# A change to a kernel

A Trainium2 kernel in raw Bass. Each change is traced through the code before it is run; then its result is given, and at the end why.

## The kernel

This version passes the check below.

~~~python
from contextlib import ExitStack
import concourse.bass as bass
from concourse import mybir
ALU = mybir.AluOpType
ACT = mybir.ActivationFunctionType
F32 = mybir.dt.float32
F32R = mybir.dt.float32r
I32 = mybir.dt.int32
U32 = mybir.dt.uint32
P = 128
BANK = 512
GROUPS = (4, 3, 3, 3) * 2
DMA = 16
def pair_rows(n_feat, first_row):
    def row(i, j):
        a, b = min(i, j % n_feat), max(i, j % n_feat)
        return first_row + a * n_feat - a * (a + 1) // 2 + b - a - 1
    near = [[row(i, i + 1 + 3 * q + t) for t in range(3)] for i in range(n_feat) for q in range(4)]
    far = [[row(n_feat // 3 * t + r, n_feat // 3 * t + r + 13) for t in range(3)] for r in range(n_feat // 3)]
    return near + far
def dlrm_program(nc, dense, indices, tables, bw0, bb0, bw1, bb1, bw2, bb2,
                 tw0, tb0, tw1, tb1, tw2, tb2, tw3, tb3, tw4, tb4, pair_row, table_ends, out):
    B, n_dense = dense.shape
    n_tab, vocab, emb = tables.shape
    CHUNKS = B // P
    NF = n_tab + 1
    n1, n2, n3, n4 = tw0.shape[1], tw1.shape[1], tw2.shape[1], tw3.shape[1]
    U0, U1 = bw0.shape[1], bw1.shape[1]
    K1, K2, K3 = n1 // P, n2 // P, n3 // P
    NG = len(GROUPS)
    FIRST = [sum(GROUPS[:g]) for g in range(NG)]
    ZS = 16
    ZR = P // ZS
    JA = 14
    PK = NF * (NF - 1) // 2 // 3
    JW = NF + 13
    assert (emb, NF, n1, n2, n3, n4) == (P, 27, 1024, 1024, 512, 256) and sum(GROUPS) == n_tab
    with ExitStack() as ctx:
        def sem(name):
            return ctx.enter_context(nc.semaphore(name))
        place = [(nc.sbuf_base + 31) // 32 * 32]
        def at(name, shape, dt, offset):
            return nc.alloc_sbuf_tensor_at(name, shape, dt, offset=offset)
        def new(name, shape, dt=F32):
            size = 4
            for n in shape[1:]:
                size *= n
            offset = place[0]
            place[0] += (size + 31) // 32 * 32
            return at(name, shape, dt, offset), offset
        def parts(name, shape):
            hi, hi_at = new(name + "_hi", shape, F32R)
            lo, lo_at = new(name + "_lo", shape, F32R)
            return hi, lo, at(name + "_raw", shape, F32, lo_at), hi_at, lo_at
        w1h, w1l, w1raw, _, _ = parts("w1", [PK, 3, n1])
        w2h, w2l, w2raw, _, _ = parts("w2", [P, K1, n2])
        w3h, w3l, w3raw, w3_at, _ = parts("w3", [P, K2, n3])
        w4h, w4l, w4raw, _, _ = parts("w4", [P, K3, n4])
        feat, _ = new("feat", [P, P, NF])
        rh, _ = new("pair_hi", [PK, 3, P], F32R)
        rl, _ = new("pair_lo", [PK, 3, P], F32R)
        rraw = rl[:, :, :].bitcast(F32)
        h1h, h1_at = new("h1_hi", [P, K1, P], F32R)
        h1l, h1l_at = new("h1_lo", [P, K1, P], F32R)
        h2h, h2_at = new("h2_hi", [P, K2, P], F32R)
        h2l, h2l_at = new("h2_lo", [P, K2, P], F32R)
        h3h, h3_at = new("h3_hi", [P, K3, P], F32R)
        h3l, _ = new("h3_lo", [P, K3, P], F32R)
        gat, _ = new("gathered", [P, n_tab, emb])
        zs, zs_at = new("gram", [P, JA, P])
        xpart, _ = new("xpart", [P, n1])
        sums, _ = new("sums", [P, n1])
        sums3, _ = new("sums3", [P, n3])
        b1, _ = new("b1", [P, n2])
        b2, _ = new("b2", [P, n3])
        b3, _ = new("b3", [P, n4])
        w5, _ = new("w5", [P, n4])
        b5, _ = new("b5", [P, 1])
        xT, _ = new("xT", [P, B])
        ident, _ = new("ident", [P, P])
        rows, _ = new("rows", [P, CHUNKS * n_tab], U32)
        prow, _ = new("prow", [PK, 3], U32)
        ends, _ = new("table_ends", [n_tab, 2])
        dotc, _ = new("dotc", [P, 1])
        logit, _ = new("logit", [P, CHUNKS])
        prob, _ = new("prob", [P, CHUNKS])
        assert place[0] <= nc.sbuf_usable_end, place[0] - nc.sbuf_usable_end
        w0h = at("w0_hi", [P, n1], F32R, h1_at)
        w0l = at("w0_lo", [P, n1], F32R, h1l_at)
        w0raw = at("w0_raw", [P, n1], F32, h1l_at)
        b0 = at("b0", [P, n1], F32, h2_at)
        xh = at("x_hi", [P, B], F32R, h2l_at)
        xl = at("x_lo", [P, B], F32R, h2l_at + 4 * B)
        stage2 = at("share_stage", [P, n1], F32, h3_at)
        idx_i = at("idx_i", [n_tab, B], I32, zs_at)
        idx_n = at("idx_n", [n_tab, B], F32, zs_at + 4 * B)
        idx_f = at("idx_f", [n_tab, B], F32, zs_at + 8 * B)
        early = [w3_at]
        def new_early(name, shape, dt=F32):
            size = 4
            for n in shape[1:]:
                size *= n
            early[0] += (size + 31) // 32 * 32
            return at(name, shape, dt, early[0] - (size + 31) // 32 * 32)
        bot0 = new_early("bot0", [P, U0 // P, B])
        bot1 = new_early("bot1", [P, U1 // P, B])
        bw0s = new_early("bw0s", [n_dense, U0])
        bw1s = new_early("bw1s", [P, U0 // P, U1])
        bw2s = new_early("bw2s", [P, U1 // P, emb])
        den = new_early("den", [P, CHUNKS * n_dense])
        denT = new_early("denT", [n_dense, B])
        brow = new_early("brow", [7, P])
        bcol = new_early("bcol", [P, 7])
        assert early[0] <= w3_at + 2 * 4 * K2 * n3
        feat_ps = [ctx.enter_context(nc.psum_tensor(f"feat_ps{i}", [P, BANK], F32)) for i in range(2)]
        gram_ps = [ctx.enter_context(nc.psum_tensor(f"gram_ps{i}", [P, BANK], F32)) for i in range(2)]
        sum_ps = [ctx.enter_context(nc.psum_tensor(f"sum_ps{i}", [P, BANK], F32)) for i in range(2)]
        turn_ps = [ctx.enter_context(nc.psum_tensor(f"turn_ps{i}", [P, BANK], F32)) for i in range(2)]
        early_ps = [sum_ps[0], sum_ps[1], gram_ps[0], gram_ps[1]]
        share_ps = [gram_ps if c == 1 else sum_ps for c in range(CHUNKS)]
        GRAM = NF * (JW + 1) * P
        gram_dram = nc.dram_tensor("gram_dram", (CHUNKS * GRAM,), F32, kind="Internal").ap()
        xpart_dram = nc.dram_tensor("xpart_dram", ((CHUNKS - 1) * P * n1,), F32, kind="Internal").ap()
        idx_in, den_in, bias_in = sem("idx_in"), sem("den_in"), sem("bias_in")
        bw0_in, bot_w_in = sem("bw0_in"), sem("bot_w_in")
        prow_in, b0_in, tail_in = sem("prow_in"), sem("b0_in"), sem("tail_in")
        w0_in, w4_in = sem("w0_in"), sem("w4_in")
        w1_in = [sem(f"w1_in{i}") for i in range(3)]
        w2_in = [sem(f"w2_in{i}") for i in range(K1 // 2)]
        w3_in = [sem(f"w3_in{i}") for i in range(K2 // 2)]
        w_hi, w_lo = sem("w_hi"), sem("w_lo")
        ident_step, ident_ready = sem("ident_step"), sem("ident_ready")
        chain = sem("vector_chain")
        late_rows = sem("late_rows_ready")
        early_turned, bcol_ready = sem("early_turned"), sem("bcol_ready")
        bot_full = sem("bot_full")
        bot_act, bot_dve = sem("bot_read_scalar"), sem("bot_read_vector")
        x_hi, x_raw, x_lo = sem("x_hi_ready"), sem("x_ready"), sem("x_lo_ready")
        xp_full = sem("xp_full")
        xp_stored = [sem(f"xp_stored{i}") for i in range(2)]
        xp_loaded = sem("xp_loaded")
        loaded = [sem(f"group_loaded{g}") for g in range(NG)]
        turned = sem("features_turned")
        feat_x, feat_even, feat_odd = sem("feat_x"), sem("feat_even"), sem("feat_odd")
        gram_done = sem("gram_done")
        gram_even, gram_odd = sem("gram_even"), sem("gram_odd")
        gram_stored, pair_loaded = sem("gram_stored"), sem("pair_loaded")
        pair_hi, pair_lo = sem("pair_hi_ready"), sem("pair_lo_ready")
        sum_full = [sem(f"sum_full{i}") for i in range(2)]
        third_full, fourth_full = sem("third_full"), sem("fourth_full")
        sum_read = [sem(f"sum_read{i}") for i in range(2)]
        third_read, fourth_read = sem("third_read"), sem("fourth_read")
        turn_full = [sem(f"turn_full{i}") for i in range(2)]
        turn_hi = [sem(f"turn_hi{i}") for i in range(2)]
        turn_lo = [sem(f"turn_lo{i}") for i in range(2)]
        dot_done, logit_done, prob_done, out_done = (
            sem("dot_done"), sem("logit_done"), sem("prob_done"), sem("out_done"))
        W0, W1, W2, W3, W4 = 0, 1, 4, 4 + K1, 4 + K1 + K2 // 2
        piece = [(w0h[:, :], w0l[:, :], w0raw[:, :], w0_in)]
        piece += [(w1h[:, t, :], w1l[:, t, :], w1raw[:, t, :], w1_in[t]) for t in range(3)]
        piece += [(w2h[:, k, :], w2l[:, k, :], w2raw[:, k, :], w2_in[k // 2]) for k in range(K1)]
        piece += [(w3h[:, k:k + 2, :], w3l[:, k:k + 2, :], w3raw[:, k:k + 2, :], w3_in[k // 2]) for k in range(0, K2, 2)]
        piece += [(w4h[:, :, :], w4l[:, :, :], w4raw[:, :, :], w4_in)]
        block = ctx.enter_context(nc.Block())
        @block.gpsimd
        def _(pool):
            pool.memset(ident[:, :], 0.0).then_inc(ident_step, 1)
            pool.wait_ge(ident_step, 1)
            pool.affine_select(out=ident[:, :], in_=ident[:, :], compare_op=ALU.not_equal, fill=1.0,
                               base=0, pattern=[[-1, P]], channel_multiplier=1).then_inc(ident_ready, 1)
            pool.wait_ge(prow_in, DMA)
            for t in range(3):
                pool.indirect_dma_start(
                    out=w1raw[:, t, :], out_offset=None, in_=tw0,
                    in_offset=bass.IndirectOffsetOnAxis(ap=prow[:, t:t + 1], axis=0),
                ).then_inc(w1_in[t], DMA)
            pool.wait_ge(turn_lo[0], 1)
            all_rows = tables.rearrange("t v e -> (t v) e")
            for c in range(CHUNKS):
                if c == 1:
                    pool.wait_ge(late_rows, 1)
                for g, size in enumerate(GROUPS):
                    if c > 0:
                        pool.wait_ge(turned, NG * (c - 1) + g + 1)
                    for k in range(FIRST[g], FIRST[g] + size):
                        col = c * n_tab + k
                        pool.indirect_dma_start(
                            out=gat[:, k, :], out_offset=None, in_=all_rows,
                            in_offset=bass.IndirectOffsetOnAxis(ap=rows[:, col:col + 1], axis=0),
                        ).then_inc(loaded[g], DMA)
        @block.sync
        def _(sp):
            sp.dma_start(idx_i[:, :], indices).then_inc(idx_in, DMA)
            sp.dma_start(ends[:, :], table_ends).then_inc(idx_in, DMA)
            sp.dma_start(prow[:, :], pair_row).then_inc(prow_in, DMA)
            sp.dma_start(den[:, :], dense.rearrange("(p c) k -> p (c k)", c=CHUNKS)).then_inc(den_in, DMA)
            sp.dma_start(bw0s[:, :], bw0).then_inc(bw0_in, DMA)
            sp.dma_start(brow[0:4, :], bb0.rearrange("(m p) -> m p", p=P)).then_inc(bias_in, DMA)
            sp.dma_start(brow[4:6, :], bb1.rearrange("(m p) -> m p", p=P)).then_inc(bias_in, DMA)
            sp.dma_start(brow[6:7, :], bb2.rearrange("(m p) -> m p", p=P)).then_inc(bias_in, DMA)
            sp.dma_start(bw1s[:, :, :], bw1.rearrange("(k p) n -> p k n", p=P)).then_inc(bot_w_in, DMA)
            sp.dma_start(bw2s[:, :, :], bw2.rearrange("(k p) n -> p k n", p=P)).then_inc(bot_w_in, DMA)
            sp.dma_start(w0raw[:, :], tw0[0:P, :]).then_inc(w0_in, DMA)
            sp.dma_start(b0[:, :], tb0.partition_broadcast(P)).then_inc(b0_in, DMA)
            w2_rows = tw1.rearrange("(k p) n -> p k n", p=P)
            w3_rows = tw2.rearrange("(k p) n -> p k n", p=P)
            def behind(g):
                sp.wait_ge(loaded[g], DMA * GROUPS[g])
            def load_w2(i):
                sp.dma_start(w2raw[:, 2 * i:2 * i + 2, :], w2_rows[:, 2 * i:2 * i + 2, :]).then_inc(w2_in[i], DMA)
            def load_w3(i):
                sp.dma_start(w3raw[:, 2 * i:2 * i + 2, :], w3_rows[:, 2 * i:2 * i + 2, :]).then_inc(w3_in[i], DMA)
            def store_share(c, stage, done):
                sp.wait_ge(sum_read[0], c + 1)
                sp.wait_ge(sum_read[1], c + 1)
                sp.dma_start(xpart_dram[(c - 1) * P * n1:c * P * n1].rearrange("(p n) -> p n", p=P),
                             stage[:, :]).then_inc(done, DMA)
            behind(0)
            load_w2(0)
            behind(1)
            load_w2(1)
            behind(3)
            load_w2(2)
            store_share(1, sums, xp_stored[0])
            behind(5)
            load_w2(3)
            behind(7)
            store_share(2, stage2, xp_stored[1])
            store_share(3, sums, xp_stored[0])
            sp.wait_ge(bot_full, 7)
            sp.wait_ge(x_hi, 1)
            sp.wait_ge(x_raw, 1)
            load_w3(0)
            load_w3(1)
            def pairs_through_dram(start, copied, stored):
                flat = gram_dram[bass.ds(start, GRAM)]
                by_row = flat[0:NF * JW * P].rearrange("(i j b) -> i j b", i=NF, j=JW)
                skewed = flat.rearrange("(i j b) -> i j b", i=NF, j=JW + 1)
                sp.wait_ge(gram_even, copied)
                sp.wait_ge(gram_odd, copied)
                sp.dma_start(by_row[:, JA:NF, :], zs[32:32 + NF, 0:NF - JA, :]).then_inc(gram_stored, DMA)
                sp.dma_start(by_row[0:13, 1:JA, :], zs[0:13, 1:JA, :]).then_inc(gram_stored, DMA)
                sp.dma_start(by_row[14:NF, NF:JW, :], zs[14:NF, 0:13, :]).then_inc(gram_stored, DMA)
                sp.wait_ge(gram_stored, stored)
                sp.dma_start(rraw[0:4 * NF, :, :].rearrange("p t b -> p (t b)"),
                             skewed[:, 1:13, :].rearrange("i (q t) b -> i q (t b)", q=4)).then_inc(pair_loaded, DMA)
                sp.dma_start(rraw[4 * NF:PK, :, :],
                             skewed[:, 13, :].rearrange("(t r) b -> r t b", t=3)).then_inc(pair_loaded, DMA)
            pairs_through_dram(0, ZR, 3 * DMA)
            load_w3(2)
            load_w3(3)
            sp.dma_start(b1[:, :], tb1.partition_broadcast(P)).then_inc(tail_in, DMA)
            sp.dma_start(w4raw[:, :, :], tw3.rearrange("(k p) n -> p k n", p=P)).then_inc(w4_in, DMA)
            sp.dma_start(b2[:, :], tb2.partition_broadcast(P)).then_inc(tail_in, DMA)
            sp.dma_start(b3[:, :], tb3.partition_broadcast(P)).then_inc(tail_in, DMA)
            sp.dma_start(w5[:, :], tw4.rearrange("n o -> (n o)").partition_broadcast(P)).then_inc(tail_in, DMA)
            sp.dma_start(b5[:, :], tb4.partition_broadcast(P)).then_inc(tail_in, DMA)
            sp.wait_ge(xp_stored[0], 2 * DMA)
            sp.wait_ge(xp_stored[1], DMA)
            with sp.Fori(0, CHUNKS - 1) as c:
                shared = sp.snap(2 * c + CHUNKS + 1)
                copied = sp.snap(ZR * c + 2 * ZR)
                stored = sp.snap(3 * DMA * c + 6 * DMA)
                xpart_at = sp.snap(c * (P * n1))
                gram_at = sp.snap((c + 1) * GRAM)
                sp.wait_ge(sum_read[0], shared)
                sp.wait_ge(sum_read[1], shared)
                sp.dma_start(xpart[:, :], xpart_dram[bass.ds(xpart_at, P * n1)].rearrange("(p n) -> p n", p=P)).then_inc(xp_loaded, DMA)
                pairs_through_dram(gram_at, copied, stored)
            sp.wait_ge(prob_done, 2)
            sp.dma_start(out.rearrange("(p c) o -> p (c o)", c=CHUNKS), prob[:, :]).then_inc(out_done, DMA)
            sp.wait_ge(out_done, DMA)
        @block.scalar
        def _(act):
            def cut(i):
                act.wait_ge(piece[i][3], DMA)
                act.activation(piece[i][0], piece[i][2], ACT.Copy).then_inc(w_hi, 1)
            def bottom_feature(c):
                act.wait_ge(gram_done, ZR * c)
                act.activation(feat[:, :, 0], xT[:, bass.ds(c * P, P)], ACT.Copy).then_inc(feat_x, 1)
            def features(c, g):
                n = GROUPS[g]
                act.wait_ge(turned, NG * c + g + 1)
                act.activation(feat[:, :, 1 + FIRST[g]:1 + FIRST[g] + n],
                               feat_ps[0][:, 0:n * P].rearrange("p (f b) -> p b f", f=n),
                               ACT.Copy).then_inc(feat_even, 1)
            def gram_out(c, cuts=()):
                act.wait_ge(gram_stored, 3 * DMA * c)
                for r in range(0, ZR, 2):
                    act.wait_ge(gram_done, ZR * c + r + 1)
                    table = gram_ps[0][0:NF, 0:ZS * NF].rearrange("p (s j) -> p j s", s=ZS)
                    act.activation(zs[0:NF, 0:JA, r * ZS:(r + 1) * ZS], table[:, 0:JA, :],
                                   ACT.Copy).then_inc(gram_even, 1)
                    act.activation(zs[32:32 + NF, 0:NF - JA, r * ZS:(r + 1) * ZS], table[:, JA:NF, :],
                                   ACT.Copy).then_inc(gram_even, 1)
                    for i in cuts[r // 2:r // 2 + 1]:
                        cut(i)
            def pairs(c):
                act.wait_ge(pair_loaded, 2 * DMA * (c + 1))
                act.activation(rh[:, :, :], rraw[:, :, :], ACT.Copy).then_inc(pair_hi, 1)
            def relu_hi(dst, half, count):
                act.wait_ge(turn_full[half], count)
                act.activation(dst, turn_ps[half][:, :].rearrange("p (k b) -> p k b", b=P),
                               ACT.Relu).then_inc(turn_hi[half], 1)
            def bottom_relu(n, dst):
                act.wait_ge(bot_full, n + 1)
                act.activation(dst, early_ps[n % 4][:, :], ACT.Relu, bias=bcol[:, n:n + 1]).then_inc(bot_act, 1)
            act.wait_ge(early_turned, 4)
            act.activation(bcol[:, :], feat_ps[0][:, 0:7], ACT.Copy).then_inc(bcol_ready, 1)
            act.wait_ge(bcol_ready, 1)
            bottom_relu(0, bot0[:, 0, :])
            bottom_relu(2, bot0[:, 2, :])
            cut(W0)
            bottom_relu(4, bot1[:, 0, :])
            for t in range(3):
                cut(W1 + t)
            act.wait_ge(bot_full, 7)
            act.activation(xh[:, :], early_ps[2][:, :], ACT.Relu, bias=bcol[:, 6:7]).then_inc(x_hi, 1)
            features(0, 0)
            act.wait_ge(x_raw, 1)
            act.activation(feat[:, :, 0], xT[:, 0:P], ACT.Copy).then_inc(feat_x, 1)
            cut(W2)
            features(0, 2)
            cut(W2 + 1)
            cut(W2 + 2)
            cut(W2 + 3)
            features(0, 4)
            cut(W2 + 4)
            cut(W2 + 5)
            features(0, 6)
            gram_out(0, (W2 + 6, W2 + 7))
            for i in range(2):
                cut(W3 + i)
            pairs(0)
            relu_hi(h1h[:, 0:4, :], 0, 1)
            relu_hi(h1h[:, 4:8, :], 1, 1)
            for i in (W3 + 2, W3 + 3, W4):
                cut(i)
            def second_out(c):
                relu_hi(h2h[:, 0:4, :], 0, 2 * c + 2)
                relu_hi(h2h[:, 4:8, :], 1, 3 * c + 2)
            with act.Fori(0, CHUNKS - 1) as c:
                bottom_feature(c + 1)
                for g in range(0, NG, 2):
                    features(c + 1, g)
                gram_out(c + 1)
                second_out(c)
                pairs(c + 1)
                relu_hi(h3h[:, :, :], 1, 3 * c + 3)
                relu_hi(h1h[:, 0:4, :], 0, 2 * c + 3)
                relu_hi(h1h[:, 4:8, :], 1, 3 * c + 4)
            second_out(CHUNKS - 1)
            relu_hi(h3h[:, :, :], 1, 3 * CHUNKS)
            for cols, chunks in ((slice(0, CHUNKS - 1), CHUNKS - 1), (slice(CHUNKS - 1, CHUNKS), CHUNKS)):
                act.wait_ge(logit_done, chunks)
                act.activation(prob[:, cols], logit[:, cols], ACT.Sigmoid, bias=b5[:, 0:1]).then_inc(prob_done, 1)
        @block.vector
        def _(dve):
            def cut(i):
                dve.wait_ge(w_hi, i + 1)
                dve.tensor_tensor(piece[i][1], piece[i][2], piece[i][0].bitcast(F32), ALU.subtract).then_inc(w_lo, 1)
            def features(c, g):
                n = GROUPS[g]
                dve.wait_ge(turned, NG * c + g + 1)
                dve.tensor_copy(feat[:, :, 1 + FIRST[g]:1 + FIRST[g] + n],
                                feat_ps[1][:, 0:n * P].rearrange("p (f b) -> p b f", f=n)).then_inc(feat_odd, 1)
            def gram_out(c, cuts=()):
                dve.wait_ge(gram_stored, 3 * DMA * c)
                for r in range(1, ZR, 2):
                    dve.wait_ge(gram_done, ZR * c + r + 1)
                    table = gram_ps[1][0:NF, 0:ZS * NF].rearrange("p (s j) -> p j s", s=ZS)
                    dve.tensor_copy(zs[0:NF, 0:JA, r * ZS:(r + 1) * ZS], table[:, 0:JA, :]).then_inc(gram_odd, 1)
                    dve.tensor_copy(zs[32:32 + NF, 0:NF - JA, r * ZS:(r + 1) * ZS],
                                    table[:, JA:NF, :]).then_inc(gram_odd, 1)
                    for i in cuts[r // 2:r // 2 + 1]:
                        cut(i)
            def pairs(c):
                dve.wait_ge(pair_hi, c + 1)
                dve.tensor_tensor(rl[:, :, :], rraw[:, :, :], rh[:, :, :].bitcast(F32), ALU.subtract).then_inc(pair_lo, 1)
            def add_bias(half, count, bias):
                dve.wait_ge(sum_full[half], count)
                dve.tensor_tensor(sums[:, half * BANK:(half + 1) * BANK], sum_ps[half][:, :], bias,
                                  ALU.add).then_inc(sum_read[half], 1)
            def relu_lo(dst, hi, half, count):
                dve.wait_ge(turn_hi[half], count)
                dve.scalar_tensor_tensor(out=dst, in0=turn_ps[half][:, :].rearrange("p (k b) -> p k b", b=P),
                                         scalar=0.0, in1=hi.bitcast(F32), op0=ALU.max,
                                         op1=ALU.subtract).then_inc(turn_lo[half], 1)
            def third_sums(c):
                dve.wait_ge(third_full, c + 1)
                dve.tensor_tensor(sums3[:, :], gram_ps[0][:, :], b2[:, :], ALU.add).then_inc(third_read, 1)
            def last_layer(c):
                dve.wait_ge(fourth_full, c + 1)
                dve.tensor_tensor(sums3[:, 0:n4], gram_ps[1][:, 0:n4], b3[:, :], ALU.add).then_inc(fourth_read, 1)
                dve.wait_ge(fourth_read, c + 1)
                last = isinstance(c, int)
                dot = logit[:, c:c + 1] if last else dotc[:, :]
                dve.scalar_tensor_tensor(out=sums3[:, n4:2 * n4], in0=sums3[:, 0:n4], scalar=0.0,
                                         in1=w5[:, :], op0=ALU.max, op1=ALU.mult,
                                         accum_out=dot).then_inc(logit_done if last else dot_done, 1)
                if last:
                    return
                dve.wait_ge(dot_done, c + 1)
                dve.tensor_copy(logit[:, bass.ds(c, 1)], dotc[:, :]).then_inc(logit_done, 1)
            steps = [0]
            def link(ins):
                steps[0] += 1
                ins.then_inc(chain, 1)
                dve.wait_ge(chain, steps[0])
            dve.wait_ge(idx_in, 2 * DMA)
            given, wrapped, row = (x[:, :].rearrange("f (p c) -> f c p", c=CHUNKS) for x in (idx_i, idx_n, idx_f))
            first_chunk, later_chunks = slice(0, 1), slice(1, CHUNKS)
            for cs in (first_chunk, later_chunks):
                link(dve.tensor_scalar(wrapped[:, cs, :], given[:, cs, :], 0.0, float(vocab), ALU.is_lt, ALU.mult))
                link(dve.scalar_tensor_tensor(out=row[:, cs, :], in0=wrapped[:, cs, :], scalar=ends[:, 0:1],
                                              in1=given[:, cs, :], op0=ALU.add, op1=ALU.add))
                link(dve.tensor_scalar(row[:, cs, :], row[:, cs, :], ends[:, 0:1], ends[:, 1:2], ALU.max, ALU.min))
                if cs == first_chunk:
                    dve.wait_ge(early_turned, 1)
                    dve.tensor_copy(rows[:, 0:n_tab], turn_ps[0][:, 0:n_tab]).then_inc(turn_lo[0], 1)
            dve.wait_ge(early_turned, 2)
            dve.tensor_copy(denT[:, :], turn_ps[1][0:n_dense, :]).then_inc(turn_lo[1], 1)
            dve.wait_ge(early_turned, 3)
            dve.tensor_copy(rows[:, n_tab:CHUNKS * n_tab],
                            gram_ps[1][:, 0:(CHUNKS - 1) * n_tab]).then_inc(late_rows, 1)
            dve.wait_ge(bcol_ready, 1)
            def bottom_relu(n, dst):
                dve.wait_ge(bot_full, n + 1)
                return dve.tensor_scalar(dst, early_ps[n % 4][:, :], bcol[:, n:n + 1], 0.0, ALU.add, ALU.max)
            bottom_relu(1, bot0[:, 1, :]).then_inc(bot_dve, 1)
            bottom_relu(3, bot0[:, 3, :]).then_inc(bot_dve, 1)
            cut(W0)
            bottom_relu(5, bot1[:, 1, :]).then_inc(bot_dve, 1)
            for t in range(3):
                cut(W1 + t)
            dve.wait_ge(x_hi, 1)
            bottom_relu(6, xT[:, :]).then_inc(x_raw, 1)
            dve.wait_ge(x_raw, 1)
            dve.tensor_tensor(xl[:, :], xT[:, :], xh[:, :].bitcast(F32), ALU.subtract).then_inc(x_lo, 1)
            features(0, 1)
            dve.wait_ge(b0_in, DMA)
            def share(c, stage):
                for half in range(2):
                    dve.wait_ge(xp_full, 2 * c + half + 1)
                    dve.tensor_tensor(stage[:, half * BANK:(half + 1) * BANK], share_ps[c][half][:, :],
                                      b0[:, half * BANK:(half + 1) * BANK], ALU.add).then_inc(sum_read[half], 1)
            share(0, xpart)
            share(1, sums)
            features(0, 3)
            cut(W2)
            cut(W2 + 1)
            share(2, stage2)
            features(0, 5)
            dve.wait_ge(xp_stored[0], DMA)
            share(3, sums)
            cut(W2 + 2)
            cut(W2 + 3)
            features(0, 7)
            cut(W2 + 4)
            gram_out(0, (W2 + 5, W2 + 6, W2 + 7))
            for i in range(2):
                cut(W3 + i)
            pairs(0)
            dve.wait_ge(xp_stored[0], 2 * DMA)
            dve.wait_ge(xp_stored[1], DMA)
            add_bias(0, 1, xpart[:, 0:BANK])
            add_bias(1, 1, xpart[:, BANK:2 * BANK])
            relu_lo(h1l[:, 0:4, :], h1h[:, 0:4, :], 0, 1)
            relu_lo(h1l[:, 4:8, :], h1h[:, 4:8, :], 1, 1)
            for i in (W3 + 2, W3 + 3, W4):
                cut(i)
            dve.wait_ge(tail_in, 5 * DMA)
            def second_out(c):
                relu_lo(h2l[:, 0:4, :], h2h[:, 0:4, :], 0, 2 * c + 2)
                add_bias(1, 2 * c + 2, b1[:, BANK:2 * BANK])
                relu_lo(h2l[:, 4:8, :], h2h[:, 4:8, :], 1, 3 * c + 2)
            with dve.Fori(0, CHUNKS - 1) as c:
                for g in range(1, NG, 2):
                    features(c + 1, g)
                add_bias(0, 2 * c + 2, b1[:, 0:BANK])
                gram_out(c + 1)
                second_out(c)
                pairs(c + 1)
                third_sums(c)
                dve.wait_ge(xp_loaded, DMA * (c + 1))
                add_bias(0, 2 * c + 3, xpart[:, 0:BANK])
                relu_lo(h3l[:, :, :], h3h[:, :, :], 1, 3 * c + 3)
                add_bias(1, 2 * c + 3, xpart[:, BANK:2 * BANK])
                relu_lo(h1l[:, 0:4, :], h1h[:, 0:4, :], 0, 2 * c + 3)
                last_layer(c)
                relu_lo(h1l[:, 4:8, :], h1h[:, 4:8, :], 1, 3 * c + 4)
            c = CHUNKS - 1
            add_bias(0, 2 * c + 2, b1[:, 0:BANK])
            second_out(c)
            third_sums(c)
            relu_lo(h3l[:, :, :], h3h[:, :, :], 1, 3 * c + 3)
            last_layer(c)
        @block.tensor
        def _(pe):
            def product(dst, left, right, first, last):
                pe.matmul(dst, left[0], right[0], start=first, stop=False)
                pe.matmul(dst, left[0], right[1], start=False, stop=False)
                return pe.matmul(dst, left[1], right[0], start=False, stop=last)
            def features(c, g):
                n = GROUPS[g]
                pe.wait_ge(loaded[g], DMA * n * (c + 1))
                if g % 2 == 0:
                    pe.wait_ge(feat_even, NG // 2 * c + g // 2)
                else:
                    pe.wait_ge(feat_odd, NG // 2 * c + g // 2)
                for k in range(n):
                    t = pe.transpose(feat_ps[g % 2][:, k * P:(k + 1) * P], gat[:, FIRST[g] + k, :], ident[:, :])
                t.then_inc(turned, 1)
            def gram(c):
                pe.wait_ge(feat_x, c + 1)
                pe.wait_ge(feat_even, NG // 2 * (c + 1))
                pe.wait_ge(feat_odd, NG // 2 * (c + 1))
                for r in range(ZR):
                    if r % 2 == 0:
                        pe.wait_ge(gram_even, 2 * (ZR // 2 * c + r // 2))
                    else:
                        pe.wait_ge(gram_odd, 2 * (ZR // 2 * c + r // 2))
                    for s in range(ZS):
                        sample = feat[:, r * ZS + s, :]
                        m = pe.matmul(gram_ps[r % 2][0:NF, s * NF:(s + 1) * NF], sample, sample, start=True, stop=True)
                    m.then_inc(gram_done, 1)
            def layer(dst, h, w, cols, tiles, count):
                for k in tiles:
                    m = product(dst, (h[0][:, k, :], h[1][:, k, :]), (w[0][:, k, cols], w[1][:, k, cols]),
                                k == 0, k == count - 1)
                return m
            halves = [slice(0, BANK), slice(BANK, 2 * BANK)]
            def first_layer(half, c=None):
                for t in range(3):
                    w = (w1h[:, t, halves[half]], w1l[:, t, halves[half]])
                    pe.matmul(sum_ps[half][:, :], rh[:, t, :], w[0], start=t == 0, stop=False)
                    pe.matmul(sum_ps[half][:, :], rh[:, t, :], w[1], start=False, stop=False)
                if c is not None:
                    pe.wait_ge(pair_lo, c + 1)
                for t in range(3):
                    m = pe.matmul(sum_ps[half][:, :], rl[:, t, :], w1h[:, t, halves[half]], start=False, stop=t == 2)
                m.then_inc(sum_full[half], 1)
            def second_layer(half, tiles):
                m = layer(sum_ps[half][:, :], (h1h, h1l), (w2h, w2l), halves[half], tiles, K1)
                if K1 - 1 in tiles:
                    m.then_inc(sum_full[half], 1)
            def turn(half, src, uses):
                pe.wait_ge(turn_lo[half], 1 + uses)
                for k in range(4):
                    t = pe.transpose(turn_ps[half][:, k * P:(k + 1) * P], src[:, k * P:(k + 1) * P], ident[:, :])
                t.then_inc(turn_full[half], 1)
            def first_and_last(c, before):
                pe.wait_ge(pair_hi, c + 1)
                first_layer(0, c)
                if before is not None:
                    pe.wait_ge(third_read, before + 1)
                    turn(1, sums3[:, :], 3 * before + 2)
                first_layer(1)
                pe.wait_ge(sum_read[0], CHUNKS + 2 * c + 1)
                turn(0, sums[:, 0:BANK], 2 * c)
                if before is not None:
                    fourth_layer(before)
                pe.wait_ge(sum_read[1], CHUNKS + 2 * c + 1)
                turn(1, sums[:, BANK:2 * BANK], 3 * c)
            def fourth_layer(c):
                pe.wait_ge(turn_lo[1], 1 + 3 * c + 3)
                pe.wait_ge(w_lo, W4 + 1)
                layer(gram_ps[1][:, 0:n4], (h3h, h3l), (w4h, w4l), slice(0, n4), range(K3), K3).then_inc(fourth_full, 1)
            def second_and_third(c, nxt):
                pe.wait_ge(turn_lo[0], 1 + 2 * c + 1)
                for k in range(K1):
                    if k == 4:
                        pe.wait_ge(turn_lo[1], 1 + 3 * c + 1)
                    second_layer(0, range(k, k + 1))
                    if nxt is not None and k % 2 == 0:
                        features(nxt, k)
                        features(nxt, k + 1)
                if nxt is not None:
                    gram(nxt)
                    pe.wait_ge(sum_read[0], CHUNKS + 2 * c + 2)
                    turn(0, sums[:, 0:BANK], 2 * c + 1)
                    second_layer(1, range(8))
                else:
                    second_layer(1, range(4))
                    pe.wait_ge(sum_read[0], CHUNKS + 2 * c + 2)
                    turn(0, sums[:, 0:BANK], 2 * c + 1)
                    second_layer(1, range(4, 8))
                pe.wait_ge(w_lo, W3 + 4)
                pe.wait_ge(gram_even, ZR * (c + 1 if nxt is None else c + 2))
                pe.wait_ge(turn_lo[0], 1 + 2 * c + 2)
                third = (gram_ps[0][:, :], (h2h, h2l), (w3h, w3l), slice(0, n3))
                layer(*third, range(2), K2)
                pe.wait_ge(sum_read[1], CHUNKS + 2 * c + 2)
                turn(1, sums[:, BANK:2 * BANK], 3 * c + 1)
                layer(*third, range(2, 4), K2)
                pe.wait_ge(turn_lo[1], 1 + 3 * c + 2)
                layer(*third, range(4, 8), K2).then_inc(third_full, 1)
            def keep_warm(n):
                for _ in range(n):
                    pe.transpose(feat_ps[1][:, 0:P], ident[:, :], ident[:, :])
            pe.wait_ge(ident_ready, 1)
            keep_warm(12)
            pe.wait_ge(chain, 3)
            by_chunk = idx_f[:, :].rearrange("f (p c) -> f c p", c=CHUNKS)
            pe.transpose(turn_ps[0][:, 0:n_tab], by_chunk[:, 0, :], ident[0:n_tab, 0:n_tab]).then_inc(early_turned, 1)
            pe.wait_ge(den_in, DMA)
            for c in range(CHUNKS):
                t = pe.transpose(turn_ps[1][0:n_dense, c * P:(c + 1) * P], den[:, c * n_dense:(c + 1) * n_dense],
                                 ident[:, :])
            t.then_inc(early_turned, 1)
            keep_warm(5)
            pe.wait_ge(chain, 6)
            for c in range(1, CHUNKS):
                t = pe.transpose(gram_ps[1][:, (c - 1) * n_tab:c * n_tab], by_chunk[:, c, :], ident[0:n_tab, 0:n_tab])
            t.then_inc(early_turned, 1)
            pe.wait_ge(bias_in, 3 * DMA)
            pe.transpose(feat_ps[0][:, 0:7], brow[:, :], ident[0:7, 0:7]).then_inc(early_turned, 1)
            pe.wait_ge(turn_lo[1], 1)
            pe.wait_ge(bw0_in, DMA)
            for n in range(4):
                if n == 3:
                    pe.wait_ge(late_rows, 1)
                pe.matmul(early_ps[n][:, :], bw0s[:, n * P:(n + 1) * P], denT[:, :], start=True,
                          stop=True).then_inc(bot_full, 1)
            pe.wait_ge(bot_w_in, 2 * DMA)
            pe.wait_ge(bot_act, 2)
            pe.wait_ge(bot_dve, 2)
            for n in range(2):
                for k in range(4):
                    m = pe.matmul(early_ps[n][:, :], bw1s[:, k, n * P:(n + 1) * P], bot0[:, k, :],
                                  start=k == 0, stop=k == 3)
                m.then_inc(bot_full, 1)
            pe.wait_ge(bot_act, 3)
            pe.wait_ge(bot_dve, 3)
            for k in range(2):
                m = pe.matmul(early_ps[2][:, :], bw2s[:, k, :], bot1[:, k, :], start=k == 0, stop=k == 1)
            m.then_inc(bot_full, 1)
            pe.wait_ge(bcol_ready, 1)
            features(0, 0)
            features(0, 1)
            def share(c):
                if c >= 2:
                    for half in range(2):
                        pe.wait_ge(sum_read[half], 1 if c == 2 else 3)
                x = (xh[:, c * P:(c + 1) * P], xl[:, c * P:(c + 1) * P])
                for half in range(2):
                    product(share_ps[c][half][:, :], x, (w0h[:, halves[half]], w0l[:, halves[half]]),
                            True, True).then_inc(xp_full, 1)
            pe.wait_ge(w_lo, W0 + 1)
            pe.wait_ge(x_lo, 1)
            share(0)
            features(0, 2)
            share(1)
            features(0, 3)
            features(0, 4)
            share(2)
            features(0, 5)
            share(3)
            features(0, 6)
            features(0, 7)
            for half in range(2):
                pe.wait_ge(sum_read[half], 2)
            gram(0)
            keep_warm(44)
            pe.wait_ge(w_lo, W1 + 3)
            for half in range(2):
                pe.wait_ge(sum_read[half], CHUNKS)
            first_and_last(0, None)
            pe.wait_ge(w_lo, W2 + K1)
            with pe.Fori(0, CHUNKS - 1) as c:
                second_and_third(c, c + 1)
                first_and_last(c + 1, c)
            second_and_third(CHUNKS - 1, None)
            pe.wait_ge(third_read, CHUNKS)
            turn(1, sums3[:, :], 3 * CHUNKS - 1)
            fourth_layer(CHUNKS - 1)
_INS = ["r_dense", "r_indices"] + ["L0_rec_" + n for n in (
    "emb_tables", "bw0", "bb0", "bw1", "bb1", "bw2", "bb2", "tw0", "tb0", "tw1", "tb1", "tw2", "tb2",
    "tw3", "tb3", "tw4", "tb4")]
def kernel(**inputs):
    import numpy as np
    import concourse.bacc as bacc
    from concourse.bass_utils import run_bass_kernel_spmd
    nc = bacc.Bacc("TRN2", target_bir_lowering=False, num_devices=1)
    arrays, args = {}, []
    def give(name, a):
        arrays[name] = a
        args.append(nc.dram_tensor(name, a.shape, mybir.dt.from_np(a.dtype), kind="ExternalInput").ap())
    for name in _INS:
        give(f"in_{name}", np.ascontiguousarray(inputs[name]))
    n_tab, vocab, emb = inputs["L0_rec_emb_tables"].shape
    give("pair_row", np.array(pair_rows(n_tab + 1, emb), np.uint32))
    first_rows = np.arange(n_tab, dtype=np.float32) * vocab
    give("table_ends", np.stack([first_rows, first_rows + vocab - 1], axis=1))
    batch = inputs["r_dense"].shape[0]
    args.append(nc.dram_tensor("out_0", (batch, 1), F32, kind="ExternalOutput").ap())
    dlrm_program(nc, *args)
    r = run_bass_kernel_spmd(nc, [arrays], core_ids=[0])
    return r.results[0]["out_0"]
~~~

## The check

Each version is built for the chip and then run in the instruction-level simulator with its race detector on. The run must end, and the outputs must be finite and agree with the reference within bounds. A version can fail by a data race, a semaphore race, a deadlock, NaN or inf, wrong values, a read of memory that it has not written, or a refusal by the build. The simulator fills memory that was never written with NaN and refuses most reads of bytes that still belong to an earlier tile.

## Change 1, to the kernel above

~~~diff
--- before.py
+++ after.py
@@ -111,7 +111,8 @@
         denT = new_early("denT", [n_dense, B])
         brow = new_early("brow", [7, P])
         bcol = new_early("bcol", [P, 7])
-        assert early[0] <= w3_at + 2 * 4 * K2 * n3
+        stage3 = at("share_stage3", [P, n1], F32, w3_at + 4 * (2 * K2 * n3 - n1))
+        assert early[0] + 4 * n1 <= w3_at + 2 * 4 * K2 * n3
         feat_ps = [ctx.enter_context(nc.psum_tensor(f"feat_ps{i}", [P, BANK], F32)) for i in range(2)]
         gram_ps = [ctx.enter_context(nc.psum_tensor(f"gram_ps{i}", [P, BANK], F32)) for i in range(2)]
         sum_ps = [ctx.enter_context(nc.psum_tensor(f"sum_ps{i}", [P, BANK], F32)) for i in range(2)]
@@ -137,7 +138,7 @@
         bot_act, bot_dve = sem("bot_read_scalar"), sem("bot_read_vector")
         x_hi, x_raw, x_lo = sem("x_hi_ready"), sem("x_ready"), sem("x_lo_ready")
         xp_full = sem("xp_full")
-        xp_stored = [sem(f"xp_stored{i}") for i in range(2)]
+        xp_stored = sem("xp_stored")
         xp_loaded = sem("xp_loaded")
         loaded = [sem(f"group_loaded{g}") for g in range(NG)]
         turned = sem("features_turned")
@@ -210,29 +211,26 @@
                 sp.dma_start(w2raw[:, 2 * i:2 * i + 2, :], w2_rows[:, 2 * i:2 * i + 2, :]).then_inc(w2_in[i], DMA)
             def load_w3(i):
                 sp.dma_start(w3raw[:, 2 * i:2 * i + 2, :], w3_rows[:, 2 * i:2 * i + 2, :]).then_inc(w3_in[i], DMA)
-            def store_share(c, stage, done):
+            def store_share(c, stage):
                 sp.wait_ge(sum_read[0], c + 1)
                 sp.wait_ge(sum_read[1], c + 1)
                 sp.dma_start(xpart_dram[(c - 1) * P * n1:c * P * n1].rearrange("(p n) -> p n", p=P),
-                             stage[:, :]).then_inc(done, DMA)
+                             stage[:, :]).then_inc(xp_stored, DMA)
             behind(0)
             load_w2(0)
             behind(1)
             load_w2(1)
             behind(3)
             load_w2(2)
-            store_share(1, sums, xp_stored[0])
-            behind(5)
+            store_share(1, sums)
+            behind(7)
             load_w2(3)
-            behind(7)
-            store_share(2, stage2, xp_stored[1])
-            store_share(3, sums, xp_stored[0])
+            store_share(2, stage2)
             sp.wait_ge(bot_full, 7)
             sp.wait_ge(x_hi, 1)
             sp.wait_ge(x_raw, 1)
             load_w3(0)
-            load_w3(1)
-            def pairs_through_dram(start, copied, stored):
+            def pairs_through_dram(start, copied, stored, meanwhile=None):
                 flat = gram_dram[bass.ds(start, GRAM)]
                 by_row = flat[0:NF * JW * P].rearrange("(i j b) -> i j b", i=NF, j=JW)
                 skewed = flat.rearrange("(i j b) -> i j b", i=NF, j=JW + 1)
@@ -241,13 +239,17 @@
                 sp.dma_start(by_row[:, JA:NF, :], zs[32:32 + NF, 0:NF - JA, :]).then_inc(gram_stored, DMA)
                 sp.dma_start(by_row[0:13, 1:JA, :], zs[0:13, 1:JA, :]).then_inc(gram_stored, DMA)
                 sp.dma_start(by_row[14:NF, NF:JW, :], zs[14:NF, 0:13, :]).then_inc(gram_stored, DMA)
+                if meanwhile is not None:
+                    meanwhile()
                 sp.wait_ge(gram_stored, stored)
                 sp.dma_start(rraw[0:4 * NF, :, :].rearrange("p t b -> p (t b)"),
                              skewed[:, 1:13, :].rearrange("i (q t) b -> i q (t b)", q=4)).then_inc(pair_loaded, DMA)
                 sp.dma_start(rraw[4 * NF:PK, :, :],
                              skewed[:, 13, :].rearrange("(t r) b -> r t b", t=3)).then_inc(pair_loaded, DMA)
-            pairs_through_dram(0, ZR, 3 * DMA)
+            pairs_through_dram(0, ZR, 3 * DMA, lambda: load_w3(1))
+            store_share(3, stage3)
             load_w3(2)
+            sp.wait_ge(xp_stored, (CHUNKS - 1) * DMA)
             load_w3(3)
             sp.dma_start(b1[:, :], tb1.partition_broadcast(P)).then_inc(tail_in, DMA)
             sp.dma_start(w4raw[:, :, :], tw3.rearrange("(k p) n -> p k n", p=P)).then_inc(w4_in, DMA)
@@ -255,8 +257,6 @@
             sp.dma_start(b3[:, :], tb3.partition_broadcast(P)).then_inc(tail_in, DMA)
             sp.dma_start(w5[:, :], tw4.rearrange("n o -> (n o)").partition_broadcast(P)).then_inc(tail_in, DMA)
             sp.dma_start(b5[:, :], tb4.partition_broadcast(P)).then_inc(tail_in, DMA)
-            sp.wait_ge(xp_stored[0], 2 * DMA)
-            sp.wait_ge(xp_stored[1], DMA)
             with sp.Fori(0, CHUNKS - 1) as c:
                 shared = sp.snap(2 * c + CHUNKS + 1)
                 copied = sp.snap(ZR * c + 2 * ZR)
@@ -430,9 +430,10 @@
             bottom_relu(1, bot0[:, 1, :]).then_inc(bot_dve, 1)
             bottom_relu(3, bot0[:, 3, :]).then_inc(bot_dve, 1)
             cut(W0)
+            cut(W1)
             bottom_relu(5, bot1[:, 1, :]).then_inc(bot_dve, 1)
-            for t in range(3):
-                cut(W1 + t)
+            cut(W1 + 1)
+            cut(W1 + 2)
             dve.wait_ge(x_hi, 1)
             bottom_relu(6, xT[:, :]).then_inc(x_raw, 1)
             dve.wait_ge(x_raw, 1)
@@ -446,23 +447,21 @@
                                       b0[:, half * BANK:(half + 1) * BANK], ALU.add).then_inc(sum_read[half], 1)
             share(0, xpart)
             share(1, sums)
+            cut(W2)
             features(0, 3)
-            cut(W2)
-            cut(W2 + 1)
             share(2, stage2)
             features(0, 5)
-            dve.wait_ge(xp_stored[0], DMA)
-            share(3, sums)
+            share(3, stage3)
+            cut(W2 + 1)
             cut(W2 + 2)
+            features(0, 7)
             cut(W2 + 3)
-            features(0, 7)
             cut(W2 + 4)
             gram_out(0, (W2 + 5, W2 + 6, W2 + 7))
             for i in range(2):
                 cut(W3 + i)
             pairs(0)
-            dve.wait_ge(xp_stored[0], 2 * DMA)
-            dve.wait_ge(xp_stored[1], DMA)
+            dve.wait_ge(xp_stored, (CHUNKS - 1) * DMA)
             add_bias(0, 1, xpart[:, 0:BANK])
             add_bias(1, 1, xpart[:, BANK:2 * BANK])
             relu_lo(h1l[:, 0:4, :], h1h[:, 0:4, :], 0, 1)
@@ -572,9 +571,9 @@
                     if k == 4:
                         pe.wait_ge(turn_lo[1], 1 + 3 * c + 1)
                     second_layer(0, range(k, k + 1))
-                    if nxt is not None and k % 2 == 0:
-                        features(nxt, k)
-                        features(nxt, k + 1)
+                    if nxt is not None and 3 <= k < 7:
+                        features(nxt, 2 * (k - 3))
+                        features(nxt, 2 * (k - 3) + 1)
                 if nxt is not None:
                     gram(nxt)
                     pe.wait_ge(sum_read[0], CHUNKS + 2 * c + 2)
@@ -595,11 +594,11 @@
                 layer(*third, range(2, 4), K2)
                 pe.wait_ge(turn_lo[1], 1 + 3 * c + 2)
                 layer(*third, range(4, 8), K2).then_inc(third_full, 1)
-            def keep_warm(n):
+            def keep_warm(n, bank):
                 for _ in range(n):
-                    pe.transpose(feat_ps[1][:, 0:P], ident[:, :], ident[:, :])
+                    pe.transpose(bank[:, 0:P], ident[:, :], ident[:, :])
             pe.wait_ge(ident_ready, 1)
-            keep_warm(12)
+            keep_warm(12, feat_ps[1])
             pe.wait_ge(chain, 3)
             by_chunk = idx_f[:, :].rearrange("f (p c) -> f c p", c=CHUNKS)
             pe.transpose(turn_ps[0][:, 0:n_tab], by_chunk[:, 0, :], ident[0:n_tab, 0:n_tab]).then_inc(early_turned, 1)
@@ -608,7 +607,7 @@
                 t = pe.transpose(turn_ps[1][0:n_dense, c * P:(c + 1) * P], den[:, c * n_dense:(c + 1) * n_dense],
                                  ident[:, :])
             t.then_inc(early_turned, 1)
-            keep_warm(5)
+            keep_warm(5, feat_ps[1])
             pe.wait_ge(chain, 6)
             for c in range(1, CHUNKS):
                 t = pe.transpose(gram_ps[1][:, (c - 1) * n_tab:c * n_tab], by_chunk[:, c, :], ident[0:n_tab, 0:n_tab])
@@ -622,6 +621,8 @@
                     pe.wait_ge(late_rows, 1)
                 pe.matmul(early_ps[n][:, :], bw0s[:, n * P:(n + 1) * P], denT[:, :], start=True,
                           stop=True).then_inc(bot_full, 1)
+            pe.wait_ge(turn_lo[0], 1)
+            keep_warm(9, turn_ps[0])
             pe.wait_ge(bot_w_in, 2 * DMA)
             pe.wait_ge(bot_act, 2)
             pe.wait_ge(bot_dve, 2)
@@ -652,16 +653,17 @@
             features(0, 2)
             share(1)
             features(0, 3)
+            share(2)
             features(0, 4)
-            share(2)
             features(0, 5)
             share(3)
+            keep_warm(10, turn_ps[0])
             features(0, 6)
             features(0, 7)
             for half in range(2):
                 pe.wait_ge(sum_read[half], 2)
             gram(0)
-            keep_warm(44)
+            keep_warm(44, turn_ps[0])
             pe.wait_ge(w_lo, W1 + 3)
             for half in range(2):
                 pe.wait_ge(sum_read[half], CHUNKS)
~~~

### Trace

1. Hunks, in diff order.
 - `stage3`: a new [P, n1] view at w3_at + 4*(2*K2*n3 - n1), with a tighter assert.
 - `xp_stored`: one semaphore replaces two.
 - sp: `behind(5)` goes and `load_w2(3)` moves behind group 7. `store_share(3)` uses `stage3` and comes after the first pairs. `load_w3(1)` becomes `meanwhile`. A wait for 48 on `xp_stored` stands before `load_w3(3)`, and the two pre-loop waits go.
 - DVE: `cut(W1)` moves before `bottom_relu(5)`, the w2 cuts are reshuffled, share 3 goes to `stage3` without its wait, and a single wait for 48 stands before `add_bias`.
 - PE: features(nxt) are issued at k = 3..6. `keep_warm` takes a bank: 9 and 10 new transposes in turn_ps[0], and the 44 move there. `share(2)` comes before `features(0, 4)`.

2. Bytes of `stage3`. BANK columns of `early_ps` hold B, so B = 512 and CHUNKS = 4. K2 = 8 and n3 = 512, so w3_hi is bytes 0..16384 and w3_lo is 16384..32768, relative to w3_at. `stage3` is 28672..32768, exactly w3raw[:, 6:8]. Early buffers, with U0 = 512, U1 = 256 and 13 dense columns: 8192 + 4096 + 2048 + 4096 + 1024 + 224 + 2048 + 512 + 32 = 22272. Adding 4096 gives 26368, at most 32768. The assert holds, and no early buffer touches `stage3`.

3. Does anything overwrite `stage3` before its store has read it? `load_w3(0)` writes 16384..20480, `load_w3(1)` 20480..24576, `load_w3(2)` 24576..28672. Only `load_w3(3)` reaches 28672. The DMA notes in the Trainium skill say that queue order is no completion order and only the full count shows that a transfer has landed. Here `sp.wait_ge(xp_stored, (CHUNKS - 1) * DMA)` stands directly before `load_w3(3)`; with three stores of 16 in total, 48 needs all of them. Share 3's own writes are ordered by the store's wait on sum_read 4 for both halves. `cut(W3 + 3)` reads only after w3_in[3].

4. Is one semaphore for three stores ambiguous? Partial counts could mix among stores in flight, but both waits ask for 48, the total ever added. No wait asks for 16 or 32, so no intermediate value is interpreted.

5. The removed wait before share 3 protected `sums` from being overwritten while store 1 read it. Share 3 no longer writes `sums`. The next writer is `add_bias(0, 1, ...)`, after `dve.wait_ge(xp_stored, 48)`. `stage2` aliases h3 hi and lo; those are first written after third_sums and turn(1), hence behind the same DVE wait. `xpart` is read at `add_bias`, and store 1 waited for sum_read 2, so share 0's writes are complete.

6. Does sp's Fori read xpart_dram too early? Its pre-loop waits went, but the wait before `load_w3(3)` is earlier on the same sequencer and covers all three stores.

7. Can the late store 3 deadlock? DVE: share 3, cuts, gram_out(0), cuts W3 and W3+1, pairs(0), then the wait for 48. sp: store 2 needs sum_read 3, then load_w3(0), then gram_even 8 and gram_odd 8, the three stores, `load_w3(1)`, pair loads, store 3. ACT's gram_out(0) gives 4 * 2 = 8, DVE's gives 8. ACT's cut(W3 + 1) comes after its gram_out, so w3_in[1] arrives without needing that cut. pairs(0) on ACT needs pair_loaded 32, which sp issues before store 3. Store 3 needs sum_read 4, and DVE did that before gram_out. No cycle.

8. `load_w3(1)` covers denT, brow and bcol. sp has passed bot_full 7, x_hi and x_raw before it, which close the last readers of bcol. It is merely later than before.

9. `load_w2(3)` behind loaded[7] = 48: Pool's chunk 0 waits on no `turned`. ACT needs w2_in[3] at W2+6, inside gram_out(0). sp before it has store 1, needing sum_read 2 from share 1. DVE's share(1) needs no w2 piece, so this proceeds.

10. DVE cut order is still W0, W1, W1+1, W1+2, W2 and upward, so w_lo counts keep their meaning. `cut(W1)` before `bottom_relu(5)`: it needs w_hi 2, given by ACT after bottom_relu(4), which needs bot_full 5. PE gives 5 and 6 with bot_dve 2 only; bot_dve 3 is wanted later. Piece w1 comes from Pool's gather after prow_in. No loop.

11. Chunk 0 on PE and DVE. DVE's `cut(W2)` before features(0,3) needs w_hi 5; ACT gives it before features(0,2), after x_raw and w2_in[0]. PE's share(2) waits sum_read 1, met by share 0. features(0,4) needs feat_even 2, features(0,5) feat_odd 2. share(3) needs sum_read 3, and DVE does share 2 right after features(0,3). features(0,7) needs feat_odd 3, from DVE's features(0,5), before share 3. DVE's cut(W2+1) and cut(W2+2) need ACT cuts issued after features(0,2), with w2_in[0] and w2_in[1]. All are reachable. gram(0) still waits for sum_read 2 before overwriting share 1's gram_ps.

12. Can `keep_warm` in turn_ps[0] collide? The PSUM page warns of two engines on one bank at once. The only early reader is DVE's rows copy, which increments turn_lo[0]; `pe.wait_ge(turn_lo[0], 1)` stands before the 9. The next reader is ACT's relu_hi, on turn_full[0] 1, given by turn(0) after all the warm-up on the same in-order engine. The transposes read only `ident` and overwrite; turn(0) rewrites all 512 columns. The 44 no longer touch feat_ps[1], which is harmless.

13. features(nxt) at k = 3: groups 0,1; k = 4: 2,3; k = 5: 4,5; k = 6: 6,7. All eight, in order, so `turned` values match. Wait for turn_lo[1] 3c+2 at k = 4: DVE gives it at the end of the previous trip (before the loop for c = 0), before its features(c+1). Before the first loop trip ACT must finish cuts W3+2, W3+3, W4; their loads need xp_stored 48 only. The middle trip c = 1 has wait 5, and c = 2 has wait 8; the order is alike. gram(nxt) still follows k = 7.

14. Weighing: no fault found. The riskiest new access is `load_w3(3)` over `stage3`, closed by the wait for 48 just before it; next is the warm-up in turn_ps[0], closed by `pe.wait_ge(turn_lo[0], 1)`. The forecast is that the version passes.

Verdict before the run: it passes the check (chance of passing: 93 in 100).

### Result

The version passed the check.

## Why change 1 passed

A near version failed with a data race:

~~~text
PsumBankConflict: PSUM bank conflict (core 0): PE WRITE(feat_ps1) and the earlier DVE READ(feat_ps1) both use PSUM bank 1, partitions 0-31, and nothing orders them: the earlier instruction is DVE instruction #28 and engine PE is only synchronized with DVE instructions through #27.
Prior Instruction I-801 : DVE TensorCopy wait:S[features_turned]>=6 out=[dt.float32@feat_61_set+18:[[3456, 128], [27, 128], [1, 3]]] in=[dt.float32@feat_ps1_set:[[512, 128], [1, 128], [128, 3]]]  update:S[feat_odd]++1
[cut]
~~~

From that version to this one:

~~~diff
--- before.py
+++ after.py
@@ -112,6 +112,6 @@
         brow = new_early("brow", [7, P])
         bcol = new_early("bcol", [P, 7])
-        stage3 = new_early("share_stage3", [P, n1])
-        assert early[0] <= w3_at + 2 * 4 * K2 * n3
+        stage3 = at("share_stage3", [P, n1], F32, w3_at + 4 * (2 * K2 * n3 - n1))
+        assert early[0] + 4 * n1 <= w3_at + 2 * 4 * K2 * n3
         feat_ps = [ctx.enter_context(nc.psum_tensor(f"feat_ps{i}", [P, BANK], F32)) for i in range(2)]
         gram_ps = [ctx.enter_context(nc.psum_tensor(f"gram_ps{i}", [P, BANK], F32)) for i in range(2)]
@@ -595,9 +595,9 @@
                 pe.wait_ge(turn_lo[1], 1 + 3 * c + 2)
                 layer(*third, range(4, 8), K2).then_inc(third_full, 1)
-            def keep_warm(n):
+            def keep_warm(n, bank):
                 for _ in range(n):
-                    pe.transpose(feat_ps[1][:, 0:P], ident[:, :], ident[:, :])
+                    pe.transpose(bank[:, 0:P], ident[:, :], ident[:, :])
             pe.wait_ge(ident_ready, 1)
-            keep_warm(12)
+            keep_warm(12, feat_ps[1])
             pe.wait_ge(chain, 3)
             by_chunk = idx_f[:, :].rearrange("f (p c) -> f c p", c=CHUNKS)
@@ -608,5 +608,5 @@
                                  ident[:, :])
             t.then_inc(early_turned, 1)
-            keep_warm(5)
+            keep_warm(5, feat_ps[1])
             pe.wait_ge(chain, 6)
             for c in range(1, CHUNKS):
@@ -622,5 +622,6 @@
                 pe.matmul(early_ps[n][:, :], bw0s[:, n * P:(n + 1) * P], denT[:, :], start=True,
                           stop=True).then_inc(bot_full, 1)
-            keep_warm(9)
+            pe.wait_ge(turn_lo[0], 1)
+            keep_warm(9, turn_ps[0])
             pe.wait_ge(bot_w_in, 2 * DMA)
             pe.wait_ge(bot_act, 2)
@@ -657,5 +658,5 @@
             features(0, 5)
             share(3)
-            keep_warm(10)
+            keep_warm(10, turn_ps[0])
             features(0, 6)
             features(0, 7)
@@ -663,5 +664,5 @@
                 pe.wait_ge(sum_read[half], 2)
             gram(0)
-            keep_warm(44)
+            keep_warm(44, turn_ps[0])
             pe.wait_ge(w_lo, W1 + 3)
             for half in range(2):
~~~

The easiest place to break is the added `keep_warm(10, turn_ps[0])`. On PE it follows `features(0, 5)` and `share(3)`, and `share(3)` waits only for `sum_read` 3, which DVE's share 2 supplies. DVE issues `features(0, 5)`, which reads feat_ps[1], after share 2, so PE has no order against that read.

The near version warmed feat_ps[1] there. The message fits exactly: DVE #28 is a TensorCopy waiting on `features_turned` >= 6, group 5's copy, and PE was synchronized only through #27. The conflicting PE write is likely the first of those ten transposes, since its instruction line is cut off. The near version's 9 come before any feature copy, and its 44 follow `gram(0)`, which waits for `feat_odd` 4.

Here the bank argument sends the transposes to turn_ps[0]. Its early reader is DVE's copy into `rows`, which increments turn_lo[0]; `pe.wait_ge(turn_lo[0], 1)` before the 9 orders all later warm-ups. The next reader, ACT's `relu_hi`, waits for turn_full[0], set by `turn(0, ...)` after the 44 on the same engine.

The deciding rule, that two engines must be ordered on a bank and quadrant, is in the message and on the PSUM skill page. Chip behaviour: not run.

The trace in hindsight. The forecast was right. Step 12 decided it: it found turn_ps[0]'s early reader, the wait before the 9 and the next reader. It did not say why feat_ps[1] would be unsafe at the 10.

Step 13 is false in "their loads need xp_stored 48 only". `load_w3(2)`, which serves W3+2, is issued before that wait, after `store_share(3, stage3)` with its wait for `sum_read` 4; only W3+3 and W4 load behind 48. The absence of a cycle still stands.

Step 2's 13 dense columns is a guess, since that shape is not printed. With it the sums 22272 and 26368 recount correctly, and the build's acceptance settles the assert. The pass settles, in the simulator, the doubts over `stage3` and deadlock.

To carry over. When filler transposes are added on PE, list the other engines' pending reads of the bank they write at that exact point, and find the wait that PE has already passed for each. A wait on an earlier instruction of the reading engine does not cover a later one.
